# A change to a kernel

A Trainium2 kernel in Tile for eight cores. Each change is traced through the code before it is run; then its result is given, and at the end why.

## The inputs

From the reference program:

~~~python
kernel_name = 'mk_flamingo_gated_d1_seqx_r8_c1f298'
~~~

The reference program's inputs, by name, type and shape, before any split over the cores:

~~~text
x: bfloat16 [32, 64, 256]
ctx_2048: bfloat16 [32, 64, 256]
g_xattn: bfloat16 [1]
g_ffn: bfloat16 [1]
L0_xattn_Wq: bfloat16 [256, 256]
L0_xattn_bq: bfloat16 [256]
L0_xattn_Wkv: bfloat16 [256, 512]
L0_xattn_bkv: bfloat16 [512]
L0_xattn_Wp: bfloat16 [256, 256]
L0_xattn_bp: bfloat16 [256]
L0_ffn_router_weight: bfloat16 [8, 256]
L0_ffn_gate_up_proj: bfloat16 [8, 352, 256]
L0_ffn_down_proj: bfloat16 [8, 256, 176]
L0_ffn_sh_gate_w: bfloat16 [704, 256]
L0_ffn_sh_up_w: bfloat16 [704, 256]
L0_ffn_sh_down_w: bfloat16 [256, 704]
L0_ffn_shared_gate_w: bfloat16 [1, 256]
~~~

## The kernel

This version passes the check below.

~~~python
import numpy as np
import concourse.bass as bass
from concourse import mybir
from concourse.kernels.custom_comms.mesh import tile_mesh_allgather_device, tile_mesh_alltoall_device
AF = mybir.ActivationFunctionType
ALU = mybir.AluOpType
AX = mybir.AxisListType
ENG = mybir.EngineType
F32 = mybir.dt.float32
F16 = mybir.dt.float16
BF = mybir.dt.bfloat16
GROUPS = [list(range(8))]
CORE = ("core_a", "core_b", "hbm")
MAGIC = 12582912.0
NT = 16
LEAD = 7
def input_shard_spec():
    return {
        "L0_xattn_Wq": (None, CORE),
        "L0_xattn_bq": (CORE,),
    }
def kernel(tc, ins, outs):
    nc = tc.nc
    x = ins["x"][:, :, :].rearrange("b s d -> (b s) d")
    ctx = ins["ctx_2048"][:, :, :].rearrange("b s d -> (b s) d")
    out = outs[0][:, :, :].rearrange("b s d -> (b s) d")
    Wq, bq = ins["L0_xattn_Wq"], ins["L0_xattn_bq"]
    Wkv, bkv = ins["L0_xattn_Wkv"], ins["L0_xattn_bkv"]
    Wp, bp = ins["L0_xattn_Wp"], ins["L0_xattn_bp"]
    rw, gup, dwn = ins["L0_ffn_router_weight"], ins["L0_ffn_gate_up_proj"], ins["L0_ffn_down_proj"]
    sg, su, sd = ins["L0_ffn_sh_gate_w"], ins["L0_ffn_sh_up_w"], ins["L0_ffn_sh_down_w"]
    sgw = ins["L0_ffn_shared_gate_w"]
    pid = nc.partition_id()
    cst_np = np.zeros((128, 257), np.float32)
    cst_np[:, 0:128] = np.eye(128)
    for h in range(2):
        for d in range(16):
            cst_np[h * 16 + d, 128 + h * 32 + d] = 1.0
    cst_np[64:, 256] = 255.0
    cst_d = nc.inline_tensor(cst_np, name="cst_c")
    ind_np = np.zeros((9, 2176), np.float16)
    for f in range(2112):
        ind_np[min(f // 176, 8), f] = 1.0
    ind_d = nc.inline_tensor(ind_np, name="ind_c")
    dd = nc.dram_tensor("down_cols", [256, 2176], BF)
    with (
        tc.sbuf_pool(name="const", bufs=1) as cp,
        tc.sbuf_pool(name="work", bufs=2) as wp,
        tc.sbuf_pool(name="epool", bufs=11) as ep,
        tc.psum_pool(name="ps1", bufs=2) as ps1,
        tc.psum_pool(name="ps2", bufs=3) as ps2,
        tc.psum_pool(name="ps3", bufs=1) as ps3,
    ):
        ctxT = cp.tile([128, 2, 2048], BF, name="ctxT")
        xT = cp.tile([128, 2, 2048], BF, name="xT")
        sqT = cp.tile([128, 2, 2048], BF, name="sqT")
        wkv = cp.tile([128, 2, 64], BF, name="wkv")
        bkv_s = cp.tile([128, 64], BF, name="bkv_s")
        wq = cp.tile([128, 2, 32], BF, name="wq")
        cst = cp.tile([128, 257], F32, name="cst")
        bqb = cp.tile([128, 32], BF, name="bqb")
        gts = cp.tile([128, 2], BF, name="gts")
        bpb = cp.tile([128, 256], BF, name="bpb")
        wps = cp.tile([128, 2, 256], BF, name="wps")
        rws = cp.tile([9, 256], BF, name="rws")
        xown = cp.tile([128, 2, 256], BF, name="xown")
        wgT = cp.tile([128, 2, 2112], BF, name="wgT")
        wuT = cp.tile([128, 2, 2112], BF, name="wuT")
        dT = cp.tile([128, 17, 256], BF, name="dT")
        ind = cp.tile([9, 17, 128], F16, name="ind")
        ident = cst[:, 0:128]
        nc.vector.memset(bkv_s[:], 0.0)
        def tr(eng, dst, src, r0, r1):
            eng.dma_start_transpose(out=dst[:, :, r0:r1], in_=src[r0:r1, :])
        tbl = cp.tile([1, 1], F32, name="tbl")
        nc.vector.memset(tbl[:], 0.0)
        xh = cp.tile([128, 2, 256], BF, name="xh")
        tr(nc.sync, ctxT, ctx, 0, 512)
        with nc.allow_non_contiguous_dma(reason="column slices of the kv weights"):
            for p in range(2):
                nc.scalar.dma_start(
                    out=wkv[:, :, p * 32 : p * 32 + 32],
                    in_=Wkv[:, bass.ds(pid * 32 + p * 256, 32)].rearrange("(k p) n -> p k n", p=128),
                )
            nc.scalar.dma_start(
                out=bkv_s[0:1, :],
                in_=bkv[:].rearrange("(p n) -> p n", p=2)[:, bass.ds(pid * 32, 32)].unsqueeze(0),
            )
        nc.scalar.activation(tbl[:], tbl[:], AF.Sqrt)
        nc.gpsimd.dma_start(out=wq[:], in_=Wq[:, :].rearrange("(k p) n -> p k n", p=128))
        nc.gpsimd.dma_start(out=xh[:], in_=x[0:256, :].rearrange("(t p) d -> p t d", p=128))
        nc.gpsimd.dma_start(out=cst[:], in_=cst_d[:, :])
        nc.gpsimd.dma_start(out=bqb[:], in_=bq[:].partition_broadcast(128))
        tr(nc.sync, xT, x, 0, 256)
        tr(nc.sync, ctxT, ctx, 512, 1024)
        tr(nc.sync, ctxT, ctx, 1024, 1536)
        tr(nc.sync, ctxT, ctx, 1536, 2048)
        tr(nc.sync, xT, x, 256, 1024)
        tr(nc.sync, xT, x, 1024, 2048)
        nc.sync.dma_start(out=gts[:, 0:1], in_=ins["g_xattn"][:].partition_broadcast(128))
        nc.sync.dma_start(out=gts[:, 1:2], in_=ins["g_ffn"][:].partition_broadcast(128))
        nc.sync.dma_start(out=rws[0:8, :], in_=rw[:, :])
        nc.sync.dma_start(out=rws[8:9, :], in_=sgw[:, :])
        nc.sync.dma_start(out=ind[:], in_=ind_d[:, :].rearrange("e (c r) -> e c r", r=128))
        nc.sync.dma_start(out=bpb[:], in_=bp[:].partition_broadcast(128))
        nc.sync.dma_start(out=wps[:], in_=Wp[:, :].rearrange("(k p) n -> p k n", p=128))
        for g in range(2):
            nc.sync.dma_start(out=xown[:, g, :], in_=x[bass.ds(pid * 128 + g * 1024, 128), :])
        nc.sync.dma_start(
            out=dd[:, 0:1408].rearrange("h (e i) -> h e i", e=8), in_=dwn[:, :, :].rearrange("e h i -> h e i")
        )
        nc.sync.dma_start(out=dd[:, 1408:2112], in_=sd[:, :])
        nc.sync.dma_start(out=dd[:, 2112:2176], in_=sd[:, 0:64])
        for e in range(8):
            nc.sync.dma_start_transpose(out=wgT[:, :, e * 176 : (e + 1) * 176], in_=gup[e, 0:176, :])
            nc.sync.dma_start_transpose(out=wuT[:, :, e * 176 : (e + 1) * 176], in_=gup[e, 176:352, :])
        nc.sync.dma_start_transpose(out=wgT[:, :, 1408:2112], in_=sg[:, :])
        nc.sync.dma_start_transpose(out=wuT[:, :, 1408:2112], in_=su[:, :])
        nc.sync.dma_start_transpose(out=dT[:], in_=dd[:, :])
        zer = cp.tile([128, 512], BF, name="zer")
        nc.vector.memset(zer[:], 0.0)
        sel0 = cp.tile([128, 128], BF, name="sel0")
        nc.vector.memset(sel0[:], 0.0)
        nc.vector.memset(sel0[0:1, :], 1.0)
        ones32 = cp.tile([32, 128], F32, name="ones32")
        nc.vector.memset(ones32[:], 1.0)
        o256 = cp.tile([128, 128], BF, name="o256")
        nc.vector.memset(o256[:], 1.0 / 256.0)
        k1024 = cp.tile([128, 1], F16, name="k1024")
        nc.vector.memset(k1024[:], 1024.0)
        one16 = cp.tile([128, 1], BF, name="one16")
        nc.vector.memset(one16[:], 1.0 / 256.0)
        mhalf = cp.tile([128, NT], F32, name="mhalf")
        nc.vector.memset(mhalf[:], -0.5)
        Kn = cp.tile([128, NT, 2, 64], BF, name="Kn")
        Qn = cp.tile([128, NT, 2, 64], BF, name="Qn")
        nc.gpsimd.memset(Kn[:, :, :, 50:64], 0.0)
        nc.gpsimd.memset(Kn[:, :, :, 48:50], 1.0)
        nc.gpsimd.memset(Qn[:, :, :, 48:64], 0.0)
        Vst = cp.tile([128, NT, 128], F16, name="Vst")
        nc.gpsimd.memset(Vst[:, :, 64:128], 1.0)
        for h in range(2):
            nc.gpsimd.memset(Vst[:, :, h * 32 + 16 : h * 32 + 32], 0.0)
        identb = cp.tile([128, 128], BF, name="identb")
        bq4 = cp.tile([128, 32], F32, name="bq4")
        wc = cp.tile([128, 2, 32], F32, name="wc")
        wch = cp.tile([128, 2, 2, 33], BF, name="wch")
        cms = cp.tile([128, 32], F32, name="cms")
        nc.vector.memset(wch[:, 0, :, 32:33], 1.0 / 256.0)
        nc.vector.memset(wch[:, 1, :, 32:33], 0.0)
        KT = cp.tile([128, 2048], BF, name="KT")
        ks = cp.tile([128, NT, 64], F32, name="ks")
        rs = cp.tile([128, NT], F32, name="rs")
        qs = cp.tile([128, NT, 34], F32, name="qs")
        QT1 = cp.tile([128, 2048], BF, name="QT1")
        QT2 = cp.tile([128, 2048], BF, name="QT2")
        svc = cp.tile([128, 2], F32, name="svc")
        vof = cp.tile([128, 1], F32, name="vof")
        tg = cp.tile([128, 2], F32, name="tg")
        rwT = cp.tile([128, 2, 9], F32, name="rwT")
        osend = [cp.tile([128, 8, 18], F32, name=f"osend{g}") for g in range(2)]
        orecv = [cp.tile([128, 8, 18], F32, name=f"orecv{g}") for g in range(2)]
        def quant(src, dst, n, order, name, te):
            sh = [128, n, 2, 16]
            lo_at, hi2_at = (16, 32) if order == "k" else (32, 16)
            am, sc, ri = (cp.tile([128, n, 2], F32, name=f"{v}{name}") for v in ("am", "sc", "ri"))
            qi, qh = (cp.tile(sh, F32, name=f"{v}{name}") for v in ("qi", "qh"))
            nc.vector.tensor_reduce(am[:], src, AX.X, ALU.max, apply_absolute_value=True)
            yield
            nc.vector.tensor_scalar(sc[:], am[:], 1.0 / 127.0, 1e-8, ALU.mult, ALU.max)
            yield
            nc.vector.reciprocal(ri[:], sc[:])
            yield
            te.tensor_tensor(qi[:], src, ri[:].unsqueeze(3).to_broadcast(sh), ALU.mult)
            yield
            nc.vector.tensor_scalar(qi[:], qi[:], MAGIC, MAGIC + 127.0, ALU.add, ALU.min)
            yield
            nc.vector.tensor_scalar(qi[:], qi[:], MAGIC - 127.0, MAGIC, ALU.max, ALU.subtract)
            yield
            hi = dst[:, :, :, 0:16]
            scb = sc[:].unsqueeze(3).to_broadcast(sh)
            if te is nc.vector:
                nc.vector.tensor_tensor(hi, qi[:], scb, ALU.mult)
            te.tensor_tensor(qh[:], qi[:], scb, ALU.mult)
            yield
            if te is not nc.vector:
                nc.scalar.copy(hi, qh[:])
                yield
            te.tensor_tensor(dst[:, :, :, lo_at : lo_at + 16], qh[:], hi, ALU.subtract)
            nc.scalar.copy(dst[:, :, :, hi2_at : hi2_at + 16], hi)
            yield
        def run(*gens, steps=None):
            gens = list(gens)
            n = 0
            while gens and (steps is None or n < steps):
                for g in list(gens):
                    try:
                        next(g)
                    except StopIteration:
                        gens.remove(g)
                n += 1
        V = {}
        def k_proj(q):
            pool, tag = (ps1, "s1") if q < 2 else (ps2, "s2")
            kv = pool.tile([128, 4, 64], F32, tag=tag, name="kvp")
            for j in range(4):
                t = q * 4 + j
                for k in range(2):
                    nc.tensor.matmul(
                        kv[:, j, :], ctxT[:, k, t * 128 : (t + 1) * 128], wkv[:, k, :], start=(k == 0), stop=False
                    )
                nc.tensor.matmul(kv[:, j, :], sel0[:], bkv_s[:], start=False, stop=True)
            nc.scalar.copy(ks[:, q * 4 : q * 4 + 4, :], kv[:])
        def k_quant(q):
            src = ks[:, q * 4 : q * 4 + 4, 0:32].rearrange("p t (h d) -> p t h d", h=2)
            return quant(src, Kn[:, q * 4 : q * 4 + 4, :, :], 4, "k", f"k{q}", nc.vector)
        def k_trans(q):
            tp = ps2.tile([128, 512], BF, tag="s2", name="ktp")
            for j in range(4):
                nc.tensor.transpose(
                    tp[:, j * 128 : (j + 1) * 128], Kn[:, q * 4 + j, :, :].rearrange("p h c -> p (h c)"), identb[:]
                )
            nc.scalar.copy(KT[:, q * 512 : (q + 1) * 512], tp[:])
        def squares(t0, n):
            c = slice(t0 * 128, (t0 + n) * 128)
            if t0 == 2:
                nc.gpsimd.tensor_tensor(sqT[:, :, c], xT[:, :, c], xT[:, :, c], ALU.mult)
            else:
                nc.scalar.activation(sqT[:, :, c], xT[:, :, c], AF.Square)
        def q_proj(t0, n):
            qp = ps2.tile([128, n, 34], F32, tag="s2", name="qp")
            for j in range(n):
                c = slice((t0 + j) * 128, (t0 + j + 1) * 128)
                for k in range(2):
                    for s in range(2):
                        nc.tensor.matmul(
                            qp[:, j, 0:33],
                            xT[:, k, c],
                            wch[:, s, k, :],
                            start=(k == 0 and s == 0),
                            stop=(k == 1 and s == 1),
                        )
            for j in range(n):
                c = slice((t0 + j) * 128, (t0 + j + 1) * 128)
                for k in range(2):
                    nc.tensor.matmul(qp[:, j, 33:34], sqT[:, k, c], one16[:], start=(k == 0), stop=(k == 1))
            nc.scalar.copy(qs[:, t0 : t0 + n, :], qp[:])
        def q_norm(t0, n):
            te = nc.gpsimd
            sl = slice(t0, t0 + n)
            m2 = cp.tile([128, n], F32, name=f"m2{t0}")
            v = cp.tile([128, n], F32, name=f"v{t0}")
            mean = qs[:, sl, 32]
            te.tensor_tensor(m2[:], mean, mean, ALU.mult)
            te.tensor_tensor(v[:], qs[:, sl, 33], m2[:], ALU.subtract)
            te.tensor_scalar(v[:], v[:], 0.0, 1e-5, ALU.max, ALU.add)
            nc.scalar.activation(m2[:], v[:], AF.Sqrt)
            yield
            nc.vector.reciprocal(rs[:, sl], m2[:])
            q = cp.tile([128, n, 32], F32, name=f"qn{t0}")
            te.tensor_tensor(q[:], qs[:, sl, 0:32], rs[:, sl].unsqueeze(2).to_broadcast([128, n, 32]), ALU.mult)
            te.tensor_tensor(q[:], q[:], bq4[:].unsqueeze(1).to_broadcast([128, n, 32]), ALU.add)
            yield
            src = q[:].rearrange("p t (h d) -> p t h d", h=2)
            yield from quant(src, Qn[:, sl, :, :], n, "q", f"q{t0}", te)
        def q_stats():
            st = cp.tile([128, 2, 6], F32, name="qst")
            mv = cp.tile([128, 2, 2], F32, name="qmv")
            nc.vector.bn_stats(st[:, 0, :], xh[:, 0, :])
            yield
            nc.vector.bn_stats(st[:, 1, :], xh[:, 1, :])
            yield
            for j in range(2):
                nc.vector.bn_aggr(mv[:, j, :], st[:, j, :])
            yield
            ve = cp.tile([128, 2], F32, name="qve")
            nc.vector.tensor_scalar(ve[:], mv[:, :, 1], 1e-5, None, ALU.add)
            nc.gpsimd.tensor_tensor(rs[:, 0:2], ve[:], mhalf[:, 0:2], ALU.pow)
            yield
        def q_weights(cm):
            nc.vector.tensor_copy(cms[:], cm[:])
            yield
            nc.vector.tensor_tensor(wc[:], wq[:], cms[:].unsqueeze(1).to_broadcast([128, 2, 32]), ALU.subtract)
            yield
            nc.vector.tensor_scalar(wc[:], wc[:], 0.25, None, ALU.mult)
            yield
            nc.vector.tensor_copy(wch[:, 0, :, 0:32], wc[:])
            yield
            nc.vector.tensor_tensor(wch[:, 1, :, 0:32], wc[:], wch[:, 0, :, 0:32], ALU.subtract)
            yield
        def q_first():
            qp = ps2.tile([128, 2, 32], F32, tag="s2", name="qp0")
            for j in range(2):
                c = slice(j * 128, (j + 1) * 128)
                for k in range(2):
                    for w in range(2):
                        nc.tensor.matmul(
                            qp[:, j, :],
                            xT[:, k, c],
                            wch[:, w, k, 0:32],
                            start=(k == 0 and w == 0),
                            stop=(k == 1 and w == 1),
                        )
            q = cp.tile([128, 2, 32], F32, name="qn0")
            V["q0"] = (qp, q)
        def q_first_quant():
            qp, q = V["q0"]
            for j in range(2):
                nc.vector.scalar_tensor_tensor(q[:, j, :], qp[:, j, :], rs[:, j : j + 1], bq4[:], ALU.mult, ALU.add)
            yield
            src = q[:].rearrange("p t (h d) -> p t h d", h=2)
            yield from quant(src, Qn[:, 0:2, :, :], 2, "q", "q0", nc.vector)
        def q_trans(t0, n):
            tp = ps2.tile([128, n * 128], BF, tag="s2", name="qtp")
            for j in range(n):
                nc.tensor.transpose(
                    tp[:, j * 128 : (j + 1) * 128], Qn[:, t0 + j, :, :].rearrange("p h c -> p (h c)"), identb[:]
                )
            nc.scalar.copy(QT1[:, t0 * 128 : (t0 + n) * 128], tp[:])
        def v_scale(part):
            if part == 0:
                V["vam"] = vam = cp.tile([128, 32], F32, name="vam")
                nc.vector.tensor_reduce(
                    vam[:], ks[:, :, 32:64].rearrange("p t c -> p c t"), AX.X, ALU.max, apply_absolute_value=True
                )
                return
            vam = V["vam"]
            vp = ps3.tile([128, 512], F32, tag="acc", name="vp")
            nc.tensor.transpose(vp[0:32, 0:128], vam[:], ident)
            V["vp"] = vp
        def v_bcast(part):
            if part == 1:
                vp2 = ps3.tile([128, 512], F32, tag="acc", name="vp2")
                nc.tensor.matmul(vp2[:, 0:32], ones32[:], V["dg"][:], start=True, stop=True)
                nc.tensor.matmul(vp2[:, 32:33], cst[0:32, 128:256], V["sv"][:], start=True, stop=True)
                V["rvb"] = rvb = cp.tile([128, 33], F32, name="rvb")
                nc.scalar.copy(rvb[:], vp2[:, 0:33])
                return
            V["sv"] = sv = cp.tile([32, 1], F32, name="sv")
            nc.vector.tensor_reduce(sv[:], V["vp"][0:32, 0:128], AX.X, ALU.max)
            nc.vector.tensor_scalar(sv[:], sv[:], 1.0 / 127.0, 1e-8, ALU.mult, ALU.max)
            rv = cp.tile([32, 1], F32, name="rv")
            nc.vector.reciprocal(rv[:], sv[:])
            dg = cp.tile([32, 32], F32, name="dg")
            nc.vector.tensor_scalar(dg[:], cst[0:32, 0:32], rv[:], None, ALU.mult)
            V["dg"] = dg
        def v_scaled():
            rvb = V["rvb"]
            vq = cp.tile([128, NT, 32], F32, name="vq")
            nc.gpsimd.tensor_tensor(
                vq[:], ks[:, :, 32:64], rvb[:, 0:32].unsqueeze(1).to_broadcast([128, NT, 32]), ALU.mult
            )
            nc.gpsimd.tensor_tensor(svc[:, 0:1], rvb[:, 32:33], cst[:, 256:257], ALU.add)
            nc.gpsimd.tensor_scalar(svc[:, 1:2], rvb[:, 32:33], -1.0, 0.0, ALU.mult, ALU.add)
            V["vq"] = vq
        def v_round():
            vq = V["vq"]
            nc.vector.tensor_scalar(vq[:], vq[:], MAGIC, MAGIC + 127.0, ALU.add, ALU.min)
            for h in range(2):
                nc.vector.tensor_scalar(
                    Vst[:, :, h * 32 : h * 32 + 16],
                    vq[:, :, h * 16 : h * 16 + 16],
                    MAGIC - 127.0,
                    MAGIC,
                    ALU.max,
                    ALU.subtract,
                )
        def v_sum():
            vsp = ps3.tile([128, 512], F32, tag="acc", name="vsp")
            for t in range(NT):
                nc.tensor.matmul(vsp[:, 0:1], Vst[:, t, :], k1024[:], start=(t == 0), stop=(t == NT - 1))
            nc.scalar.activation(vof[:], vsp[:, 0:1], AF.Identity, scale=svc[:, 1:2])
        mp, nm, Et, Rt, acc, accs = {}, {}, {}, {}, {}, {}
        S1 = {}
        def scores(i):
            t, kc = i // 4, i % 4
            S1[i] = s = ps1.tile([128, 2, 512], F32, tag="s1", name="s1")
            for h in range(2):
                nc.tensor.matmul(
                    s[:, h, :],
                    QT1[64 * h : 64 * h + 64, t * 128 : (t + 1) * 128],
                    KT[64 * h : 64 * h + 64, kc * 512 : (kc + 1) * 512],
                    start=True,
                    stop=True,
                )
        def row_max(i):
            t, kc = i // 4, i % 4
            if kc == 0:
                mp[t] = wp.tile([128, 4, 2], F32, name="mp")
            nc.vector.tensor_reduce(mp[t][:, kc, :], S1[i][:], AX.X, ALU.max)
            if kc == 3:
                nm[t] = wp.tile([128, 2], F32, name="nm")
                nc.vector.tensor_reduce(nm[t][:], mp[t][:].rearrange("p k h -> p h k"), AX.X, ALU.max, negate=True)
        def neg_max(t):
            nc.gpsimd.tensor_copy(Qn[:, t, :, 48:49], nm[t][:].unsqueeze(2))
            nc.gpsimd.tensor_tensor(Qn[:, t, :, 49:50], nm[t][:].unsqueeze(2), Qn[:, t, :, 48:49], ALU.subtract)
        def q2_trans(t):
            tp = ps3.tile([128, 128], BF, tag="acc", name="q2p")
            nc.tensor.transpose(tp[:], Qn[:, t, :, :].rearrange("p h c -> p (h c)"), identb[:])
            nc.scalar.copy(QT2[:, t * 128 : (t + 1) * 128], tp[:])
        def scores_t(j):
            tj, kj = j // 4, j % 4
            Et[j] = ep.tile([128, 2, 4, 128], F16, name="E")
            s2 = [ps2.tile([128, 4, 128], F32, tag="s2", name="s2") for _ in range(2)]
            for a in range(4):
                kt = kj * 4 + a
                for h in range(2):
                    nc.tensor.matmul(
                        s2[h][:, a, :],
                        KT[64 * h : 64 * h + 64, kt * 128 : (kt + 1) * 128],
                        QT2[64 * h : 64 * h + 64, tj * 128 : (tj + 1) * 128],
                        start=True,
                        stop=True,
                    )
            for h in range(2):
                nc.scalar.activation(Et[j][:, h, :, :], s2[h][:], AF.Exp)
            Rt[j] = ep.tile([128, 2, 4, 128], F16, name="R")
            eng = nc.vector if j >= 57 else nc.gpsimd
            eng.tensor_scalar(
                Rt[j][:].rearrange("p h a q -> p (h a q)"),
                Et[j][:].rearrange("p h a q -> p (h a q)"),
                255.0,
                1024.0,
                ALU.mult,
                ALU.add,
            )
        def values(js):
            for j in js:
                tj, kj = j // 4, j % 4
                if kj == 0:
                    acc[tj] = ps3.tile([128, 128], F32, tag="acc", name="acc")
                for a in range(4):
                    kt = kj * 4 + a
                    for m in range(4):
                        src = (Rt if m < 2 else Et)[j][:, m % 2, a, :]
                        nc.tensor.matmul(
                            acc[tj][32 * m : 32 * m + 32, :],
                            Vst[:, kt, 32 * m : 32 * m + 32],
                            src,
                            start=(kt == 0),
                            stop=(kt == NT - 1),
                            skip_group_check=True,
                        )
        def drain(t):
            accs[t] = wp.tile([128, 128], F32, name="accs")
            if t < 13:
                nc.scalar.activation(accs[t][:], acc[t][:], AF.Identity, bias=vof[:], scale=svc[:, 0:1])
            else:
                nc.vector.tensor_scalar(accs[t][:], acc[t][:], svc[:, 0:1], vof[:], ALU.mult, ALU.add)
        def out_trans(t):
            pool, tag = (ps3, "acc") if t < 12 else (ps2, "s2")
            op = pool.tile([128, 128], F32, tag=tag, name="op")
            nc.tensor.transpose(op[:], accs[t][:], ident)
            accs[t] = op
        def out_send(t):
            op4 = accs[t][:].rearrange("p (g c) -> p g c", c=32)
            o = osend[t // 8]
            copy = nc.scalar.copy if t < 12 else nc.vector.tensor_copy
            copy(o[:, t % 8, 0:16].bitcast(BF).rearrange("p (h d) -> p h d", h=2), op4[:, 0:2, 0:16])
            copy(o[:, t % 8, 16:18], op4[:, 2:4, 0])
        def exchange(g):
            tile_mesh_alltoall_device(tc, orecv[g][:], osend[g][:], replica_groups=GROUPS)
        F = [{}, {}]
        def fps(g):
            return ps1 if g == 0 else ps2
        def ftag(g):
            return "s1" if g == 0 else "s2"
        def warm(n):
            w = ps1.tile([128, 512], F32, tag="s1", name="warm")
            for _ in range(n):
                nc.tensor.matmul(w[:], zer[:, 0:128], zer[:], start=True, stop=True)
        def f_bias(g):
            F[g]["xb"] = xb = cp.tile([128, 256], F32, name=f"xb{g}")
            nc.vector.scalar_tensor_tensor(xb[:], bpb[:], tg[:, 0:1], xown[:, g, :], ALU.mult, ALU.add)
        def f_onorm(g):
            rz = wp.tile([128, 8, 2], F32, name="rz")
            F[g]["on"] = on = wp.tile([128, 8, 32], BF, name="on")
            nc.vector.reciprocal(rz[:], orecv[g][:, :, 16:18])
            nc.vector.tensor_tensor(
                on[:].rearrange("p r (h d) -> p r h d", h=2),
                orecv[g][:, :, 0:16].bitcast(BF).rearrange("p r (h d) -> p r h d", h=2),
                rz[:].unsqueeze(3).to_broadcast([128, 8, 2, 16]),
                ALU.mult,
            )
        def f_proj(g):
            on = F[g]["on"]
            tp = ps2.tile([128, 2, 128], BF, tag="s2", name="otp")
            for k in range(2):
                nc.tensor.transpose(tp[:, k, :], on[:].rearrange("p r c -> p (r c)")[:, k * 128 : (k + 1) * 128], identb[:])
            oT = wp.tile([128, 2, 128], BF, name="oT")
            (nc.scalar.copy if g == 0 else nc.vector.tensor_copy)(oT[:], tp[:])
            F[g]["oT"] = oT
        def f_wp(g):
            oT = F[g]["oT"]
            y = ps2.tile([128, 256], F32, tag="s2", name="y")
            for k in range(2):
                nc.tensor.matmul(y[:], oT[:, k, :], wps[:, k, :], start=(k == 0), stop=(k == 1))
            if g == 0:
                ys = cp.tile([128, 256], F32, name="ys")
                nc.scalar.copy(ys[:], y[:])
                y = ys
            F[g]["y"] = y
        def f_resid(g):
            F[g]["x1"] = x1 = cp.tile([128, 256], F32, name=f"x1{g}")
            nc.vector.scalar_tensor_tensor(x1[:], F[g]["y"][:], tg[:, 0:1], F[g]["xb"][:], ALU.mult, ALU.add)
            st2 = wp.tile([128, 6], F32, name="st2")
            F[g]["mv2"] = mv2 = wp.tile([128, 2], F32, name="mv2")
            nc.vector.bn_stats(st2[:], x1[:])
            nc.vector.bn_aggr(mv2[:], st2[:])
            F[g]["rstd"] = rstd = wp.tile([128, 1], F32, name="rstd")
            ve = wp.tile([128, 1], F32, name="ve")
            nc.vector.tensor_scalar(ve[:], mv2[:, 1:2], 1e-5, None, ALU.add)
            nc.gpsimd.tensor_tensor(rstd[:], ve[:], mhalf[:, 0:1], ALU.pow)
        def f_norm(g):
            F[g]["xc"] = xc = wp.tile([128, 256], F32, name="xc")
            nc.vector.tensor_scalar(xc[:], F[g]["x1"][:], F[g]["mv2"][:, 0:1], F[g]["rstd"][:], ALU.subtract, ALU.mult)
        def f_xt(g):
            xp = ps2.tile([128, 2, 128], F32, tag="s2", name="xp")
            for k in range(2):
                nc.tensor.transpose(xp[:, k, :], F[g]["xc"][:, k * 128 : (k + 1) * 128], ident)
            F[g]["xnT"] = xnT = cp.tile([128, 2, 128], BF, name=f"xnT{g}")
            F[g]["xf"] = xf = wp.tile([128, 2, 128], F32, name="xf")
            nc.scalar.copy(xnT[:], xp[:])
            (nc.scalar.copy if g == 0 else nc.vector.tensor_copy)(xf[:], xp[:])
        def f_route(g):
            xf = F[g]["xf"]
            lg = fps(g).tile([128, 9], F32, tag=ftag(g), name="lg")
            for k in range(2):
                nc.tensor.matmul(lg[:], xf[:, k, :], rwT[:, k, :], start=(k == 0), stop=(k == 1))
            F[g]["ls"] = ls = wp.tile([128, 9], F32, name="ls")
            nc.vector.tensor_copy(ls[:], lg[:])
            F[g]["m8"] = m8 = wp.tile([128, 8], F32, name="m8")
            nc.vector.max(m8[:], ls[:, 0:8])
            td2 = wp.tile([128, 2], F32, name="td2")
            nc.vector.tensor_tensor(td2[:, 0:1], m8[:, 0:1], m8[:, 1:2], ALU.subtract)
            nc.vector.tensor_copy(td2[:, 1:2], ls[:, 8:9])
            F[g]["th"] = th = wp.tile([128, 2], F32, name="th")
            nc.scalar.activation(th[:], td2[:], AF.Tanh, scale=0.5)
        def f_combine(g):
            ls, m8, th = F[g]["ls"], F[g]["m8"], F[g]["th"]
            u2 = wp.tile([128, 1], F32, name="u2")
            nc.vector.tensor_scalar(u2[:], th[:, 0:1], -0.5, 0.5, ALU.mult, ALU.add)
            F[g]["cb"] = cb = cp.tile([128, 9], F32, name=f"cb{g}")
            c2 = wp.tile([128, 8], F32, name="c2")
            nc.vector.tensor_scalar(cb[:, 0:8], ls[:, 0:8], m8[:, 1:2], u2[:], ALU.is_ge, ALU.mult)
            nc.vector.tensor_scalar(c2[:], ls[:, 0:8], m8[:, 0:1], th[:, 0:1], ALU.is_ge, ALU.mult)
            nc.vector.tensor_tensor(cb[:, 0:8], cb[:, 0:8], c2[:], ALU.add)
            nc.vector.tensor_scalar(cb[:, 8:9], th[:, 1:2], 0.5, 0.5, ALU.mult, ALU.add)
        def chunks(b):
            return range(4 * b, min(4 * b + 4, 17))
        def rows(c):
            return 128 if c < 16 else 64
        def f_cbt(g):
            tp = fps(g).tile([9, 128], F32, tag=ftag(g), name="cbp")
            nc.tensor.transpose(tp[:], F[g]["cb"][:], ident)
            F[g]["cbT"] = cbT = cp.tile([9, 128], F16, name=f"cbT{g}")
            nc.vector.tensor_copy(cbT[:], tp[:])
            F[g]["cbS"] = cp.tile([128, 17, 128], F16, name=f"cbS{g}")
        def f_cbs(g, b, copy):
            p = ps2.tile([128, 4, 128], F32, tag="s2", name="cbb")
            cs = chunks(b)
            pr = rows(cs[0])
            for i, c in enumerate(cs):
                nc.tensor.matmul(p[0:pr, i, :], ind[:, c, 0:pr], F[g]["cbT"][:], start=True, stop=True)
            copy(F[g]["cbS"][0:pr, cs[0] : cs[-1] + 1, :], p[0:pr, 0 : len(cs), :])
        def f_gates(g, b):
            F[g]["G", b] = G = ps1.tile([128, 2, 4, 128], F32, tag="s1", name="G")
            for i, c in enumerate(chunks(b)):
                pr = rows(c)
                for u, w in ((0, wgT), (1, wuT)):
                    for k in range(2):
                        nc.tensor.matmul(
                            G[0:pr, u, i, :],
                            w[:, k, c * 128 : c * 128 + pr],
                            F[g]["xnT"][:, k, :],
                            start=(k == 0),
                            stop=(k == 1),
                        )
        def f_act(g, b):
            G, cs = F[g]["G", b], chunks(b)
            n, pr = len(cs), rows(cs[0])
            sl = wp.tile([128, 4, 128], F32, name="sl")
            nc.scalar.activation(sl[0:pr, 0:n, :], G[0:pr, 0, 0:n, :], AF.Silu)
            F[g]["h1", b] = h1 = wp.tile([128, 4, 128], BF, name="h1")
            nc.vector.tensor_tensor(h1[0:pr, 0:n, :], sl[0:pr, 0:n, :], G[0:pr, 1, 0:n, :], ALU.mult)
        def f_comb(g, b):
            cs = chunks(b)
            n, pr = len(cs), rows(cs[0])
            F[g]["hT", b] = hT = wp.tile([128, 4, 128], BF, name="hT")
            nc.vector.tensor_tensor(
                hT[0:pr, 0:n, :], F[g]["h1", b][0:pr, 0:n, :], F[g]["cbS"][0:pr, cs[0] : cs[-1] + 1, :], ALU.mult
            )
        def f_down(g, b):
            if b == 0:
                F[g]["z"] = ps3.tile([128, 256], F32, tag="acc", name="z")
            for i, c in enumerate(chunks(b)):
                pr = rows(c)
                nc.tensor.matmul(
                    F[g]["z"][:], F[g]["hT", b][0:pr, i, :], dT[0:pr, c, :], start=(c == 0), stop=(c == 16)
                )
        def f_out(g):
            F[g]["fo"] = fo = cp.tile([128, 256], BF, name=f"fo{g}")
            nc.vector.scalar_tensor_tensor(fo[:], F[g]["z"][:], tg[:, 1:2], F[g]["x1"][:], ALU.mult, ALU.add)
        def f_store(g):
            fa = cp.tile([128, 8, 256], BF, name=f"fa{g}")
            tile_mesh_allgather_device(tc, fa[:], F[g]["fo"][:], "R p f -> S p R f", replica_groups=GROUPS)
            nc.sync.dma_start(
                out=out[g * 1024 : (g + 1) * 1024, :].rearrange("(r p) d -> p r d", p=128), in_=fa[:]
            )
        with tc.manual_schedule(engines={ENG.PE, ENG.Activation, ENG.DVE, ENG.Pool}):
            wz = ps2.tile([128, 512], F32, tag="s2", name="wz")
            for _ in range(8):
                nc.tensor.matmul(wz[:], zer[:, 0:128], zer[:], start=True, stop=True)
            cm = ps3.tile([128, 32], F32, tag="acc", name="cm")
            for k in range(2):
                nc.tensor.matmul(cm[:], o256[:], wq[:, k, :], start=(k == 0), stop=(k == 1))
            run(q_weights(cm), q_stats())
            nc.gpsimd.tensor_copy(identb[:], ident)
            nc.vector.tensor_scalar(bq4[:], bqb[:], 0.25, None, ALU.mult)
            kq = [k_quant(q) for q in range(4)]
            k_proj(0)
            q_first()
            k_proj(1)
            k_proj(2)
            qq0 = q_first_quant()
            run(kq[0], steps=2)
            run(kq[0], qq0)
            k_trans(0)
            q_trans(0, 2)
            k_proj(3)
            scores(0)
            squares(2, 6)
            run(kq[1], kq[2])
            k_trans(1)
            scores(1)
            k_trans(2)
            q_proj(2, 6)
            row_max(0)
            run(kq[3], steps=5)
            qq1 = q_norm(2, 6)
            run(qq1, steps=1)
            row_max(1)
            scores(2)
            run(kq[3])
            k_trans(3)
            squares(8, 8)
            run(qq1, steps=1)
            row_max(2)
            scores(3)
            run(qq1, steps=4)
            q_proj(8, 8)
            qq2 = q_norm(8, 8)
            run(qq2, steps=1)
            nc.scalar.activation(tg[:], gts[:], AF.Tanh)
            row_max(3)
            pv_at, drain_at, op_at = {}, {}, {}
            for t in range(NT):
                p = {13: 66, 14: 68, 15: 70}.get(t, 4 * t + 15)
                pv_at[p] = [4 * t, 4 * t + 1]
                pv_at[p + 1] = [4 * t + 2, 4 * t + 3]
                drain_at[p + 1] = t
                op_at[{13: 68, 14: 70, 15: 71}.get(t, p + 3)] = t
            q2_at = {4 * t + 5: t for t in range(NT)}
            for i in range(4, 72):
                if i < 64:
                    scores(i)
                if i >= 4 and i % 4 == 0 and (i - 4) // 4 < NT:
                    neg_max((i - 4) // 4)
                if i < 64:
                    row_max(i)
                if i == 4:
                    run(qq1, steps=3)
                    v_scale(0)
                    run(qq2, steps=1)
                if i == 5:
                    run(qq1)
                if i == 6:
                    v_scale(1)
                    v_bcast(0)
                if i == 7:
                    q_trans(2, 2)
                    v_bcast(1)
                    v_scaled()
                if i == 8:
                    run(qq2, steps=4)
                if i == 9:
                    v_round()
                if i == 10:
                    run(qq2, steps=3)
                if i == 11:
                    v_sum()
                if i == 12:
                    run(qq2)
                if i == 13:
                    q_trans(4, 4)
                if i in (22, 30, 38, 46):
                    q_trans(8 + (i - 22) // 4, 2)
                if i == 64:
                    rp = ps2.tile([128, 2, 16], BF, tag="s2", name="rp")
                    for k in range(2):
                        nc.tensor.transpose(rp[:, k, 0:9], rws[:, k * 128 : (k + 1) * 128], identb[0:9, 0:9])
                    nc.vector.tensor_copy(rwT[:], rp[:, :, 0:9])
                if 0 <= i - LEAD < 64:
                    scores_t(i - LEAD)
                if i in pv_at:
                    values(pv_at[i])
                if i in drain_at:
                    drain(drain_at[i])
                if i in q2_at:
                    q2_trans(q2_at[i])
                if i in op_at:
                    out_trans(op_at[i])
                    out_send(op_at[i])
                    if op_at[i] % 8 == 7:
                        exchange(op_at[i] // 8)
                if i == 53:
                    f_onorm(0)
                if i == 55:
                    f_proj(0)
                    f_bias(0)
                if i == 56:
                    f_wp(0)
                if i == 57:
                    f_resid(0)
                if i == 60:
                    f_norm(0)
                if i == 62:
                    f_xt(0)
                if i == 65:
                    f_bias(1)
                    f_route(0)
                if i == 67:
                    f_combine(0)
                if i == 69:
                    f_cbt(0)
            f_gates(0, 0)
            f_gates(0, 1)
            for b in range(5):
                f_cbs(0, b, nc.vector.tensor_copy)
                f_act(0, b)
                f_comb(0, b)
                if b + 2 < 5:
                    f_gates(0, b + 2)
                if b >= 1:
                    f_down(0, b - 1)
            f_down(0, 4)
            f_onorm(1)
            f_proj(1)
            f_out(0)
            f_wp(1)
            warm(2)
            f_resid(1)
            f_store(0)
            warm(3)
            f_norm(1)
            f_xt(1)
            warm(1)
            f_route(1)
            f_gates(1, 0)
            f_gates(1, 1)
            f_combine(1)
            f_act(1, 0)
            f_act(1, 1)
            f_cbt(1)
            f_cbs(1, 0, nc.scalar.copy)
            f_cbs(1, 1, nc.scalar.copy)
            f_comb(1, 0)
            f_gates(1, 2)
            f_down(1, 0)
            f_act(1, 2)
            f_comb(1, 1)
            f_gates(1, 3)
            f_cbs(1, 2, nc.scalar.copy)
            f_down(1, 1)
            f_act(1, 3)
            f_cbs(1, 3, nc.scalar.copy)
            f_comb(1, 2)
            f_gates(1, 4)
            f_cbs(1, 4, nc.scalar.copy)
            f_down(1, 2)
            f_act(1, 4)
            f_comb(1, 3)
            f_down(1, 3)
            f_comb(1, 4)
            f_down(1, 4)
            f_out(1)
            f_store(1)
~~~

## The check

Each version is built for the chip and then run in the instruction-level simulator with its race detector on. The run must end, and the outputs must be finite and agree with the reference within bounds. A version can fail by a data race, a semaphore race, a deadlock, NaN or inf, wrong values, a read of memory that it has not written, or a refusal by the build. The simulator fills memory that was never written with NaN and refuses most reads of bytes that still belong to an earlier tile. Tile gives a tile its slot at its first write; tiles of one tag take their slots in the order in which the code first writes them, while other ready work may be reordered; a deadlock over slots is found when the kernel is built.

## Change 1, to the kernel above

~~~diff
--- before.py
+++ after.py
@@ -395,7 +395,8 @@
             nc.gpsimd.tensor_copy(Qn[:, t, :, 48:49], nm[t][:].unsqueeze(2))
             nc.gpsimd.tensor_tensor(Qn[:, t, :, 49:50], nm[t][:].unsqueeze(2), Qn[:, t, :, 48:49], ALU.subtract)
         def q2_trans(t):
-            tp = ps3.tile([128, 128], BF, tag="acc", name="q2p")
+            pool, tag = (ps3, "acc") if t < 15 else (ps1, "s1")
+            tp = pool.tile([128, 128], BF, tag=tag, name="q2p")
             nc.tensor.transpose(tp[:], Qn[:, t, :, :].rearrange("p h c -> p (h c)"), identb[:])
             nc.scalar.copy(QT2[:, t * 128 : (t + 1) * 128], tp[:])
         def scores_t(j):
@@ -443,12 +444,12 @@
                         )
         def drain(t):
             accs[t] = wp.tile([128, 128], F32, name="accs")
-            if t < 13:
+            if t < 12:
                 nc.scalar.activation(accs[t][:], acc[t][:], AF.Identity, bias=vof[:], scale=svc[:, 0:1])
             else:
                 nc.vector.tensor_scalar(accs[t][:], acc[t][:], svc[:, 0:1], vof[:], ALU.mult, ALU.add)
         def out_trans(t):
-            pool, tag = (ps3, "acc") if t < 12 else (ps2, "s2")
+            pool, tag = (ps3, "acc") if t < 12 else (ps1, "s1")
             op = pool.tile([128, 128], F32, tag=tag, name="op")
             nc.tensor.transpose(op[:], accs[t][:], ident)
             accs[t] = op
@@ -512,15 +513,21 @@
             nc.vector.tensor_scalar(ve[:], mv2[:, 1:2], 1e-5, None, ALU.add)
             nc.gpsimd.tensor_tensor(rstd[:], ve[:], mhalf[:, 0:1], ALU.pow)
         def f_norm(g):
+            F[g]["xcb"] = xcb = wp.tile([128, 256], BF, name="xcb")
             F[g]["xc"] = xc = wp.tile([128, 256], F32, name="xc")
-            nc.vector.tensor_scalar(xc[:], F[g]["x1"][:], F[g]["mv2"][:, 0:1], F[g]["rstd"][:], ALU.subtract, ALU.mult)
+            for o in (xcb, xc):
+                nc.vector.tensor_scalar(o[:], F[g]["x1"][:], F[g]["mv2"][:, 0:1], F[g]["rstd"][:], ALU.subtract, ALU.mult)
         def f_xt(g):
+            xb = ps2.tile([128, 2, 128], BF, tag="s2", name="xbp")
+            for k in range(2):
+                nc.tensor.transpose(xb[:, k, :], F[g]["xcb"][:, k * 128 : (k + 1) * 128], identb[:])
+            F[g]["xnT"] = xnT = cp.tile([128, 2, 128], BF, name=f"xnT{g}")
+            nc.scalar.copy(xnT[:], xb[:])
+        def f_xft(g):
             xp = ps2.tile([128, 2, 128], F32, tag="s2", name="xp")
             for k in range(2):
                 nc.tensor.transpose(xp[:, k, :], F[g]["xc"][:, k * 128 : (k + 1) * 128], ident)
-            F[g]["xnT"] = xnT = cp.tile([128, 2, 128], BF, name=f"xnT{g}")
             F[g]["xf"] = xf = wp.tile([128, 2, 128], F32, name="xf")
-            nc.scalar.copy(xnT[:], xp[:])
             (nc.scalar.copy if g == 0 else nc.vector.tensor_copy)(xf[:], xp[:])
         def f_route(g):
             xf = F[g]["xf"]
@@ -534,6 +541,9 @@
             td2 = wp.tile([128, 2], F32, name="td2")
             nc.vector.tensor_tensor(td2[:, 0:1], m8[:, 0:1], m8[:, 1:2], ALU.subtract)
             nc.vector.tensor_copy(td2[:, 1:2], ls[:, 8:9])
+            F[g]["td2"] = td2
+        def f_tanh(g):
+            td2 = F[g]["td2"]
             F[g]["th"] = th = wp.tile([128, 2], F32, name="th")
             nc.scalar.activation(th[:], td2[:], AF.Tanh, scale=0.5)
         def f_combine(g):
@@ -557,20 +567,25 @@
             nc.vector.tensor_copy(cbT[:], tp[:])
             F[g]["cbS"] = cp.tile([128, 17, 128], F16, name=f"cbS{g}")
         def f_cbs(g, b, copy):
-            p = ps2.tile([128, 4, 128], F32, tag="s2", name="cbb")
+            p = fps(g).tile([128, 4, 128], F32, tag=ftag(g), name="cbb")
             cs = chunks(b)
             pr = rows(cs[0])
             for i, c in enumerate(cs):
                 nc.tensor.matmul(p[0:pr, i, :], ind[:, c, 0:pr], F[g]["cbT"][:], start=True, stop=True)
             copy(F[g]["cbS"][0:pr, cs[0] : cs[-1] + 1, :], p[0:pr, 0 : len(cs), :])
         def f_gates(g, b):
-            F[g]["G", b] = G = ps1.tile([128, 2, 4, 128], F32, tag="s1", name="G")
+            if g == 0 and b == 2:
+                G = [ps2.tile([128, 4, 128], F32, tag="s2", name="G2") for _ in range(2)]
+            else:
+                G2 = ps1.tile([128, 2, 4, 128], F32, tag="s1", name="G")
+                G = [G2[:, u, :, :] for u in range(2)]
+            F[g]["G", b] = G
             for i, c in enumerate(chunks(b)):
                 pr = rows(c)
                 for u, w in ((0, wgT), (1, wuT)):
                     for k in range(2):
                         nc.tensor.matmul(
-                            G[0:pr, u, i, :],
+                            G[u][0:pr, i, :],
                             w[:, k, c * 128 : c * 128 + pr],
                             F[g]["xnT"][:, k, :],
                             start=(k == 0),
@@ -580,13 +595,13 @@
             G, cs = F[g]["G", b], chunks(b)
             n, pr = len(cs), rows(cs[0])
             sl = wp.tile([128, 4, 128], F32, name="sl")
-            nc.scalar.activation(sl[0:pr, 0:n, :], G[0:pr, 0, 0:n, :], AF.Silu)
+            nc.scalar.activation(sl[0:pr, 0:n, :], G[0][0:pr, 0:n, :], AF.Silu)
             F[g]["h1", b] = h1 = wp.tile([128, 4, 128], BF, name="h1")
-            nc.vector.tensor_tensor(h1[0:pr, 0:n, :], sl[0:pr, 0:n, :], G[0:pr, 1, 0:n, :], ALU.mult)
+            nc.vector.tensor_tensor(h1[0:pr, 0:n, :], sl[0:pr, 0:n, :], G[1][0:pr, 0:n, :], ALU.mult)
         def f_comb(g, b):
             cs = chunks(b)
             n, pr = len(cs), rows(cs[0])
-            F[g]["hT", b] = hT = wp.tile([128, 4, 128], BF, name="hT")
+            F[g]["hT", b] = hT = cp.tile([128, 4, 128], BF, name=f"hT{b}{g}")
             nc.vector.tensor_tensor(
                 hT[0:pr, 0:n, :], F[g]["h1", b][0:pr, 0:n, :], F[g]["cbS"][0:pr, cs[0] : cs[-1] + 1, :], ALU.mult
             )
@@ -655,11 +670,13 @@
             row_max(3)
             pv_at, drain_at, op_at = {}, {}, {}
             for t in range(NT):
-                p = {13: 66, 14: 68, 15: 70}.get(t, 4 * t + 15)
+                p = {13: 65, 14: 67, 15: 69}.get(t, 4 * t + 15)
                 pv_at[p] = [4 * t, 4 * t + 1]
                 pv_at[p + 1] = [4 * t + 2, 4 * t + 3]
                 drain_at[p + 1] = t
-                op_at[{13: 68, 14: 70, 15: 71}.get(t, p + 3)] = t
+                op_at[{12: 65, 13: 67, 14: 69, 15: 71}.get(t, p + 3)] = t
+            pv_at[69], pv_at[70], pv_at[71] = [60], [61], [62, 63]
+            drain_at[71] = drain_at.pop(70)
             q2_at = {4 * t + 5: t for t in range(NT)}
             for i in range(4, 72):
                 if i < 64:
@@ -726,62 +743,77 @@
                     f_norm(0)
                 if i == 62:
                     f_xt(0)
-                if i == 65:
+                    f_xft(0)
+                if i == 64:
                     f_bias(1)
                     f_route(0)
-                if i == 67:
+                if i == 66:
+                    f_tanh(0)
                     f_combine(0)
-                if i == 69:
+                if i == 68:
                     f_cbt(0)
-            f_gates(0, 0)
+                if i in (69, 70):
+                    for b in range(0, 3) if i == 69 else range(3, 5):
+                        f_cbs(0, b, nc.vector.tensor_copy)
+                if i == 70:
+                    f_gates(0, 0)
             f_gates(0, 1)
-            for b in range(5):
-                f_cbs(0, b, nc.vector.tensor_copy)
-                f_act(0, b)
-                f_comb(0, b)
-                if b + 2 < 5:
-                    f_gates(0, b + 2)
-                if b >= 1:
-                    f_down(0, b - 1)
-            f_down(0, 4)
+            f_gates(0, 2)
+            f_act(0, 0)
+            f_comb(0, 0)
+            f_gates(0, 3)
+            f_act(0, 1)
+            f_comb(0, 1)
+            f_gates(0, 4)
+            f_act(0, 2)
+            f_comb(0, 2)
+            f_down(0, 0)
+            f_down(0, 1)
+            f_act(0, 3)
+            f_comb(0, 3)
             f_onorm(1)
             f_proj(1)
+            f_act(0, 4)
+            f_comb(0, 4)
+            f_down(0, 2)
+            f_wp(1)
+            f_down(0, 3)
+            f_resid(1)
+            f_down(0, 4)
             f_out(0)
-            f_wp(1)
-            warm(2)
-            f_resid(1)
             f_store(0)
+            f_norm(1)
             warm(3)
-            f_norm(1)
             f_xt(1)
-            warm(1)
+            f_xft(1)
+            f_gates(1, 0)
             f_route(1)
-            f_gates(1, 0)
             f_gates(1, 1)
+            f_act(1, 0)
+            f_tanh(1)
             f_combine(1)
-            f_act(1, 0)
             f_act(1, 1)
             f_cbt(1)
+            f_gates(1, 2)
+            f_act(1, 2)
             f_cbs(1, 0, nc.scalar.copy)
             f_cbs(1, 1, nc.scalar.copy)
             f_comb(1, 0)
-            f_gates(1, 2)
+            f_gates(1, 3)
+            f_comb(1, 1)
+            f_act(1, 3)
+            f_cbs(1, 2, nc.scalar.copy)
             f_down(1, 0)
-            f_act(1, 2)
-            f_comb(1, 1)
-            f_gates(1, 3)
-            f_cbs(1, 2, nc.scalar.copy)
-            f_down(1, 1)
-            f_act(1, 3)
-            f_cbs(1, 3, nc.scalar.copy)
             f_comb(1, 2)
             f_gates(1, 4)
+            f_act(1, 4)
+            f_cbs(1, 3, nc.scalar.copy)
             f_cbs(1, 4, nc.scalar.copy)
+            f_down(1, 1)
+            f_comb(1, 3)
             f_down(1, 2)
-            f_act(1, 4)
-            f_comb(1, 3)
+            f_comb(1, 4)
             f_down(1, 3)
-            f_comb(1, 4)
             f_down(1, 4)
             f_out(1)
             f_store(1)
~~~

### Trace

1. Inventory, in diff order.
- `q2_trans`: t = 15 moves from ps3 "acc" to ps1 "s1".
- `drain`: t = 12 moves to VectorE.
- `out_trans`: t ≥ 12 moves from "s2" to "s1".
- `f_norm`: new bf16 `xcb` in `wp`.
- `f_xt`: transposes `xcb` into a bf16 "s2" tile. New `f_xft` does the fp32 half.
- `f_route` is split, and `f_tanh` takes the Tanh.
- `f_cbs`: the g = 0 tile moves to "s1".
- `f_gates`/`f_act`: `G` becomes a pair, and (0, 2) uses two "s2" tiles.
- `f_comb`: `hT` becomes ten `cp` tiles. `h1` stays in `wp`.
- `pv_at`, `drain_at`, `op_at` are retimed.
- The calls at i = 62 to 70 and the whole tail are reordered.

2. PSUM size. "s1" is [128, 2, 512] F32, 4 KiB or 2 banks, times 2 gives 4. "s2" gives 3 and "acc" gives 1, so the total is 8 banks. No new tile exceeds its slot: a `G2` of [128, 4, 128] F32 is 2 KiB, one bank.

3. SBUF total, each tile rounded to 32 B.
- `const` before the change: 135552.
- `work`: 8160 × 2 = 16320.
- `epool`: 11 × 4096 = 45056.
- The sum is 196928. The change adds 10 × 1024 for `hT`, removes 2048, and adds 2 × 512 for `xcb`: +9216, giving 206144.
- Against about 208 KiB, about 6,700 bytes remain. Any storage inside the mesh helpers is not printed.

4. Retimed tables, by hand.
- t = 12: values at 63 and 64, drain 64, out 65.
- t = 13: values 65 and 66, drain 66, out 67.
- t = 14: values 67 and 68, drain 68, out 69.
- t = 15: `[60]` at 69, `[61]` at 70, `[62, 63]` at 71, drain 71, out 71.
- `scores_t(j)` runs at i = j + 7, so j = 60 is at 67 and j = 63 at 70. Each value read follows its write.
- `E` has 11 slots. E(63) at i = 70 reuses E(52), read at 65. These tables close.

5. "acc" order near the end: acc[11] drained at 60, `q2p`(14) at 61, `op`(11) at 62, acc[12] drained at 64, acc[13] first written at 65. `q2p`(15) also falls at 65, where "acc" would be held across 65 and 66, but `if t < 15 else (ps1, "s1")` takes it out. QT2 for tile 15 is written at 65, before `scores_t(60)` at 67.

6. "s1" order from i = 62: scores(62), scores(63), `lg` at 64, `q2p`(15) and `op`(12) at 65, `op`(13) at 67, `cbp` at 68, `op`(14) and `cbb`0..2 at 69, `cbb`3, 4 and G(0,0) at 70, `op`(15) at 71, G(0,1).
Could one wait on a reader issued later? `row_max(63)`, the `ls` copy, the QT2 copy, the VectorE copies of `out_send`, and the `f_cbs` copy all stand before the next claim of their slot. G(0,0) holds one slot while `op`(15) uses the other. G(0,3) needs G(0,0), read by `f_act(0, 0)` above it; G(0,4) needs G(0,1), read by `f_act(0, 1)`. No cycle.

7. "s2" in the tail: G2 takes two slots, `otp` the third, and `y` comes after `f_act(0, 2)` frees the pair. First writes of the two G2 tiles come in order, u = 0 then u = 1. `z`(0) stays on "acc" until `f_out(0)`, and `z`(1) begins at `f_down(1, 0)`, later. Its accumulation bank has no other user between.

8. New operands. `xcb` is bf16 in SBUF and its transpose writes a bf16 PSUM tile through `identb`, matching types. ScalarE reads PSUM, which the Trainium skill's PSUM page permits in any dtype. `xb` inside `f_xt` is local, so `F[g]["xb"]` still holds the bias tile. `td2` is stored before `f_tanh` in both groups. `G2[:, u, :, :]` followed by `[0:pr, i, :]` names the same bytes as before. The names `hT{b}{g}` are all distinct.

9. `wp` tags, two slots each, group 0. `h1`(0,0) is read by `f_comb(0, 0)` before `h1`(0,1), and every later `f_act(0, b)` is followed directly by its `f_comb(0, b)`. All group 0 `h1` tiles are read before group 1.

10. `wp` tags, group 1. The new order is `f_act(1, 0)`, `f_tanh(1)`, `f_combine(1)`, `f_act(1, 1)`, `f_cbt(1)`, `f_gates(1, 2)`, `f_act(1, 2)`, `f_cbs(1, 0, ...)`, `f_cbs(1, 1, ...)`, `f_comb(1, 0)`.
`sl` first: `sl`(1,2) needs `sl`(1,0), read by the VectorE multiply inside `f_act(1, 0)`, already issued. That is fine.
`h1 = wp.tile([128, 4, 128], BF, name="h1")`: `h1`(1,0) takes slot A and `h1`(1,1) takes slot B. The third, `h1`(1,2), is first written by the VectorE `tensor_tensor` in `f_act(1, 2)`. It needs A, whose only reader is the VectorE `tensor_tensor` of `f_comb(1, 0)`, three calls later.

11. Can the reader go first? Both instructions are on VectorE, and the block is `tc.manual_schedule(engines={ENG.PE, ENG.Activation, ENG.DVE, ENG.Pool})`, which fixes VectorE to the written order. So the write of `h1`(1,2) waits for a release behind it in its own queue. In the old order `f_comb(1, 0)` preceded `f_act(1, 2)`, so at most two `h1` tiles were live. The change freed `hT` from the two-slot limit but left `h1` under it.

12. Remaining tail: `f_act(1, 3)` follows `f_comb(1, 1)` and `f_act(1, 4)` follows `f_comb(1, 2)`, so each of those has at most two live `h1` tiles. "s1" for G(1,2) needs G(1,0), read in `f_act(1, 0)`. The only cycle is the one in step 10.

13. Weighing: the PSUM moves, tables and names close, and space fits with about 6,700 bytes left on the printed sum. The three live `h1` tiles on two slots, with writer ahead of releaser on one ordered engine, fail on every schedule. The forecast is a slot deadlock on tag `h1`, found while the kernel is built.

Verdict before the run: it deadlocks (chance of passing: 4 in 100).

### Result

The version deadlocked.

~~~text
concourse.bass_interp.DeadlockException: Deadlock detected!
Tile h1_3489 (needed by I-3490, InstTensorTensor from kernel.py::600) is waiting for a slot of tag 'h1' (without tag= or offset=, a tile's tag is its name) of pool 'work' (bufs=2); all of that tag's slots are held by h1_3449, h1_3463.
If the tiles on a line above must be live at the same time, raise bufs= for their tag or give some of them another tag.
Core 0, ins I-3504, InstTensorTensor from kernel.py::605 deadlocked waiting for instruction I-3490, InstTensorTensor from kernel.py::600 to start in instruction I-3504
Core 0, ins I-3523, InstTensorTensor from kernel.py::605 deadlocked waiting for instruction I-3504, InstTensorTensor from kernel.py::605 to start in instruction I-3523
Core 0, ins I-3527, InstTensorTensor from kernel.py::600 deadlocked waiting for instruction I-3523, InstTensorTensor from kernel.py::605 to start in instruction I-3527
Core 0, ins I-3527, InstTensorTensor from kernel.py::600 deadlocked waiting for instruction I-3490, InstTensorTensor from kernel.py::600 to start in instruction I-3527
Core 0, ins I-3535, InstMatmult from kernel.py::613 deadlocked waiting for instruction I-3504, InstTensorTensor from kernel.py::605 to complete in instruction I-3535
Core 0, ins I-3536, InstMatmult from kernel.py::613 deadlocked waiting for instruction I-3504, InstTensorTensor from kernel.py::605 to complete in instruction I-3536
Core 0, ins I-3536, InstMatmult from kernel.py::613 deadlocked waiting for instruction I-3535, InstMatmult from kernel.py::613 to start in instruction I-3536
Core 0, ins I-3537, InstMatmult from kernel.py::613 deadlocked waiting for instruction I-3536, InstMatmult from kernel.py::613 to start in instruction I-3537
Core 0, ins I-3538, InstMatmult from kernel.py::613 deadlocked w
~~~

## Trying a fix

Step 10 found this fault. h1_3489 is `h1`(1,2), written by I-3490; h1_3449 and h1_3463 are `h1`(1,0) and `h1`(1,1). I-3504 is `f_comb(1, 0)`, queued behind it. The repair gives `h1`(1,2) its own tile; ten such tiles would exceed the about 6,700 spare bytes.

~~~diff
--- before.py
+++ after.py
@@ -597,5 +597,6 @@
             sl = wp.tile([128, 4, 128], F32, name="sl")
             nc.scalar.activation(sl[0:pr, 0:n, :], G[0][0:pr, 0:n, :], AF.Silu)
-            F[g]["h1", b] = h1 = wp.tile([128, 4, 128], BF, name="h1")
+            hp = cp if (g, b) == (1, 2) else wp
+            F[g]["h1", b] = h1 = hp.tile([128, 4, 128], BF, name="h1")
             nc.vector.tensor_tensor(h1[0:pr, 0:n, :], sl[0:pr, 0:n, :], G[1][0:pr, 0:n, :], ALU.mult)
         def f_comb(g, b):
~~~

With `h1`(1,2) in `cp`, `h1`(1,3) follows `f_comb(1, 0)` and `h1`(1,4) follows `f_comb(1, 1)`, so two work slots suffice. The extra 1024 bytes leave about 5,700 on the printed sum. The later `s1`, `s2` and `acc` claims also come after their releasing readers. The remaining risks are storage inside the mesh helpers and a hidden fault that the deadlock kept from showing; both look small. Chance of passing: 86 in 100.

The patched version passed the check.

The run confirms that a slot of its own for `h1`(1,2) removes the deadlock and, in the simulator only (no chip run was made), that the retimed tail ends with outputs in bounds. The patch cures the fault: it adds no order and gives up no part of the change, only 1024 bytes. The pass shows that about 5,700 spare bytes on the printed sum suffice, not how much storage the mesh helpers take. It is not the only possible repair: a third slot for `h1`, which the message suggests, or `f_comb(1, 0)` with its `f_cbs(1, 0, ...)` ahead of `f_act(1, 2)` would also break this wait. Neither was run.

## Why change 1 failed

The deciding rule comes from the check's statement of slots, the code and the message: with a fixed engine order, a tile's first write cannot wait for a release queued behind it on that engine. Before the change, `f_comb(1, 0)` stood ahead of `f_act(1, 2)`, so two slots of `h1` sufficed.

On a chip. The build stops while the instructions are being ordered, so no program exists and nothing reaches a chip.

The trace in hindsight. Steps 10 and 11 decided it, and both hold: three live `h1` tiles on two slots, with the writer ahead of the releaser on VectorE. The forecast named the tag and the stage at which the build would stop.

Step 3 rested on storage in the mesh helpers that is not printed, and the failing version never ran. The patched version needs 1024 bytes more on the printed tiles, 207168 in all, and passed, so space was not a second fault. It keeps the tail order and the PSUM tags, so its pass supports steps 5 to 7, and also step 12, which found no other cycle.

To carry over. When calls are reordered under `tc.manual_schedule`, count for every tag, at each first write, the tiles whose last access, read or write, is not yet issued, the new one included, and compare that count with `bufs`. A count above `bufs` deadlocks only where the releasing access is itself held behind the waiting write, on the same engine as here or through other engines. Do this also for a tag whose own lines did not change, as `h1` here beside the freed `hT`.
